# List staging moved from the second gather slot to the tail of the accumulator, with split zeroing and the list spread interleaved with the early KV steps

A Trainium2 kernel in raw Bass, reviewed for correctness before it was run.

## The reference

~~~python
import numpy as np
import jax
import jax.numpy as jnp
def _softmax(x, axis=-1):
    return jax.nn.softmax(x, axis=axis)
def _gelu(x):
    return jax.nn.gelu(x, approximate=True)
def _silu(x):
    return jax.nn.silu(x)
def _sigmoid(x):
    return jax.nn.sigmoid(x)
def _layernorm(x, axis=-1, eps=1e-05):
    m = jnp.mean(x, axis=axis, keepdims=True)
    v = jnp.var(x, axis=axis, keepdims=True)
    return (x - m) / jnp.sqrt(v + eps)
def _scatter_add(tgt, idx, src, axis=0):
    return tgt.at[idx].add(src)
def _segment_sum(src, seg, n):
    return jax.ops.segment_sum(src, seg, n)
kernel_name = 'mk_gps_d1_gnn_r8_06b73c'
def setup_inputs(seed: int=0):
    np.random.seed(seed)
    _w = jnp.asarray
    def _rec_inputs():
        import jax
        import jax.numpy as jnp
        _gk = jax.random.key(seed)
        x = -0.0002117 + 1 * jax.random.normal(jax.random.fold_in(_gk, 1), (12500, 256), jnp.float32)
        src = jax.random.randint(jax.random.fold_in(_gk, 2), (200000,), 0, 12500, jnp.int32)
        dst = jax.random.randint(jax.random.fold_in(_gk, 3), (200000,), 0, 12500, jnp.int32)
        _o = jnp.argsort(dst, stable=True)
        src = src[_o]
        dst = dst[_o]
        return (x, src, dst)
    x, src, dst = _rec_inputs()
    def _L0_gnn_setup():
        import jax, jax.numpy as jnp
        import numpy as np
        N = 12500
        E = 200000
        IN = 256
        H = 4
        C = 64
        key = jax.random.key(seed)
        k1, k2, k3, k4, k5, k6 = jax.random.split(key, 6)
        x = jax.random.normal(k1, (N, IN), dtype=jnp.float32)
        edge_index = jax.random.randint(k2, (2, E), 0, N, dtype=jnp.int64)
        W = jax.random.normal(k3, (IN, H * C), dtype=jnp.float32) * (1.0 / np.sqrt(IN))
        att_src = jax.random.normal(k4, (H, C), dtype=jnp.float32) * 0.1
        att_dst = jax.random.normal(k5, (H, C), dtype=jnp.float32) * 0.1
        bias = jax.random.normal(k6, (H * C,), dtype=jnp.float32) * 0.01
        return {'x': x, 'edge_index': edge_index, 'W': W, 'att_src': att_src, 'att_dst': att_dst, 'bias': bias}
    _L0_gnn_all = _L0_gnn_setup()
    _L0_gnn_in = {k: v for k, v in _L0_gnn_all.items() if k in ('W', 'att_src', 'att_dst', 'bias')}
    del _L0_gnn_all
    def _L0_mix_setup():
        import jax, jax.numpy as jnp
        import numpy as np
        MIDC = 256
        HEADS = 8
        HEADC = MIDC // HEADS
        EPS = 1e-05
        def _ln(x, gamma, beta):
            mu = jnp.mean(x, axis=-1, keepdims=True)
            var = jnp.var(x, axis=-1, keepdims=True)
            return (x - mu) * jax.lax.rsqrt(var + EPS) * gamma + beta
        key = jax.random.key(seed)
        ks = jax.random.split(key, 8)
        B, HW, C = (8, 512, MIDC)
        s = 1.0 / np.sqrt(C)
        return {'x': jax.random.normal(ks[0], (B, HW, C), jnp.float32), 'w_qkv': jax.random.normal(ks[1], (C, 3 * C), jnp.float32) * s, 'b_qkv': jnp.zeros((3 * C,), jnp.float32), 'kln_g': jnp.ones((HEADC,), jnp.float32), 'kln_b': jnp.zeros((HEADC,), jnp.float32), 'vln_g': jnp.ones((HEADC,), jnp.float32), 'vln_b': jnp.zeros((HEADC,), jnp.float32), 'w1': jax.random.normal(ks[2], (C, C), jnp.float32) * s, 'b1': jnp.zeros((C,), jnp.float32), 'w2': jax.random.normal(ks[3], (C, C), jnp.float32) * s, 'b2': jnp.zeros((C,), jnp.float32)}
    _L0_mix_all = _L0_mix_setup()
    _L0_mix_in = {k: v for k, v in _L0_mix_all.items() if k in ('w_qkv', 'b_qkv', 'kln_g', 'kln_b', 'vln_g', 'vln_b', 'w1', 'b1', 'w2', 'b2')}
    del _L0_mix_all
    def _L0_ffn_setup():
        import jax, jax.numpy as jnp
        import numpy as np
        B, S, D = (8, 512, 256)
        H = 4 * D
        CAPACITY = 0.5
        key = jax.random.key(seed)
        ks = jax.random.split(key, 6)
        x = jax.random.normal(ks[0], (B, S, D), dtype=jnp.float32)
        attention_mask = jnp.zeros((B, 1, 1, S), dtype=jnp.float32)
        wr = jax.random.normal(ks[1], (D, 1), dtype=jnp.float32) * 0.02
        br = jnp.zeros((1,), dtype=jnp.float32)
        w1 = jax.random.normal(ks[2], (D, H), dtype=jnp.float32) * 0.02
        b1 = jnp.zeros((H,), dtype=jnp.float32)
        w2 = jax.random.normal(ks[3], (H, D), dtype=jnp.float32) * 0.02
        b2 = jnp.zeros((D,), dtype=jnp.float32)
        return {'x': x, 'attention_mask': attention_mask, 'wr': wr, 'br': br, 'w1': w1, 'b1': b1, 'w2': w2, 'b2': b2}
    _L0_ffn_all = _L0_ffn_setup()
    _L0_ffn_in = {k: v for k, v in _L0_ffn_all.items() if k in ('attention_mask', 'wr', 'br', 'w1', 'b1', 'w2', 'b2')}
    del _L0_ffn_all
    return {'x': x, 'src': src, 'dst': dst, 'L0_gnn_W': _L0_gnn_in['W'], 'L0_gnn_att_src': _L0_gnn_in['att_src'], 'L0_gnn_att_dst': _L0_gnn_in['att_dst'], 'L0_gnn_bias': _L0_gnn_in['bias'], 'L0_mix_w_qkv': _L0_mix_in['w_qkv'], 'L0_mix_b_qkv': _L0_mix_in['b_qkv'], 'L0_mix_kln_g': _L0_mix_in['kln_g'], 'L0_mix_kln_b': _L0_mix_in['kln_b'], 'L0_mix_vln_g': _L0_mix_in['vln_g'], 'L0_mix_vln_b': _L0_mix_in['vln_b'], 'L0_mix_w1': _L0_mix_in['w1'], 'L0_mix_b1': _L0_mix_in['b1'], 'L0_mix_w2': _L0_mix_in['w2'], 'L0_mix_b2': _L0_mix_in['b2'], 'L0_ffn_attention_mask': _L0_ffn_in['attention_mask'], 'L0_ffn_wr': _L0_ffn_in['wr'], 'L0_ffn_br': _L0_ffn_in['br'], 'L0_ffn_w1': _L0_ffn_in['w1'], 'L0_ffn_b1': _L0_ffn_in['b1'], 'L0_ffn_w2': _L0_ffn_in['w2'], 'L0_ffn_b2': _L0_ffn_in['b2']}
def reference(x, src, dst, L0_gnn_W, L0_gnn_att_src, L0_gnn_att_dst, L0_gnn_bias, L0_mix_w_qkv, L0_mix_b_qkv, L0_mix_kln_g, L0_mix_kln_b, L0_mix_vln_g, L0_mix_vln_b, L0_mix_w1, L0_mix_b1, L0_mix_w2, L0_mix_b2, L0_ffn_attention_mask, L0_ffn_wr, L0_ffn_br, L0_ffn_w1, L0_ffn_b1, L0_ffn_w2, L0_ffn_b2):
    import jax
    import jax.numpy as jnp
    def _L0_gnn_ref(x, edge_index, W, att_src, att_dst, bias):
        import jax, jax.numpy as jnp
        import numpy as np
        N = 12500
        E = 200000
        IN = 256
        H = 4
        C = 64
        n = x.shape[0]
        loops = jnp.arange(n, dtype=edge_index.dtype)
        src = jnp.concatenate([edge_index[0], loops])
        dst = jnp.concatenate([edge_index[1], loops])
        xp = (x @ W).reshape(n, H, C)
        a_src = jnp.einsum('nhc,hc->nh', xp, att_src)
        a_dst = jnp.einsum('nhc,hc->nh', xp, att_dst)
        alpha = jax.nn.leaky_relu(a_src[src] + a_dst[dst], negative_slope=0.2)
        amax = jax.ops.segment_max(alpha, dst, num_segments=n)
        amax = jnp.where(jnp.isfinite(amax), amax, 0.0)
        ex = jnp.exp(alpha - amax[dst])
        denom = jax.ops.segment_sum(ex, dst, num_segments=n)
        w = ex / denom[dst]
        msg = xp[src] * w[..., None]
        agg = jax.ops.segment_sum(msg, dst, num_segments=n)
        out = agg.reshape(n, H * C) + bias
        return jax.nn.elu(out)
    def _L0_mix_ref(x, w_qkv, b_qkv, kln_g, kln_b, vln_g, vln_b, w1, b1, w2, b2):
        import jax, jax.numpy as jnp
        import numpy as np
        MIDC = 256
        HEADS = 8
        HEADC = MIDC // HEADS
        EPS = 1e-05
        def _ln(x, gamma, beta):
            mu = jnp.mean(x, axis=-1, keepdims=True)
            var = jnp.var(x, axis=-1, keepdims=True)
            return (x - mu) * jax.lax.rsqrt(var + EPS) * gamma + beta
        B, HW, C = x.shape
        bias = x
        qkv = (x @ w_qkv + b_qkv).reshape(B, HW, HEADS, 3 * HEADC)
        qkv = qkv.transpose(0, 2, 1, 3)
        q, k, v = jnp.split(qkv, 3, axis=-1)
        k = _ln(k, kln_g, kln_b)
        v = _ln(v, vln_g, vln_b)
        kv = jnp.einsum('bhnd,bhne->bhde', k, v) / HW
        out = jnp.einsum('bhnd,bhde->bhne', q, kv)
        out = out.transpose(0, 2, 1, 3).reshape(B, HW, C)
        ret = out + bias
        h = jax.nn.gelu(ret @ w1 + b1, approximate=False)
        return h @ w2 + b2 + bias
    def _L0_ffn_ref(x, attention_mask, wr, br, w1, b1, w2, b2):
        import jax, jax.numpy as jnp
        import numpy as np
        B, S, D = (8, 512, 256)
        H = 4 * D
        CAPACITY = 0.5
        b, s, d = x.shape
        weights = (jnp.einsum('bsd,do->bso', x, wr) + br)[..., 0]
        k = max(1, int(CAPACITY * s))
        kk = k - 1 if k > 1 else 1
        _, idx = jax.lax.top_k(weights, k)
        sel_idx = idx[:, :kk]
        sel = jnp.take_along_axis(x, sel_idx[:, :, None], axis=1)
        h = jax.nn.gelu(jnp.einsum('bkd,dh->bkh', sel, w1) + b1)
        y = jnp.einsum('bkh,hd->bkd', h, w2) + b2
        w_sel = jnp.take_along_axis(weights, sel_idx, axis=1)
        y = y * w_sel[..., None]
        batch_idx = jnp.arange(b)[:, None]
        processed = jnp.zeros_like(x).at[batch_idx, sel_idx].set(y)
        return processed + x
    edge_index = jnp.stack([src, dst])
    xn = _layernorm(x, axis=-1)
    x = x + _L0_gnn_ref(xn, edge_index, L0_gnn_W, L0_gnn_att_src, L0_gnn_att_dst, L0_gnn_bias) + _L0_mix_ref(xn[None], L0_mix_w_qkv, L0_mix_b_qkv, L0_mix_kln_g, L0_mix_kln_b, L0_mix_vln_g, L0_mix_vln_b, L0_mix_w1, L0_mix_b1, L0_mix_w2, L0_mix_b2)[0]
    x = x + _L0_ffn_ref(_layernorm(x, axis=-1)[None], L0_ffn_attention_mask, L0_ffn_wr, L0_ffn_br, L0_ffn_w1, L0_ffn_b1, L0_ffn_w2, L0_ffn_b2)[0]
    return x
_drawn_inputs = setup_inputs
def setup_inputs(seed=0):
    import zlib
    import numpy as np
    out = dict(_drawn_inputs(seed))
    spreads = {'L0_mix_b_qkv': (0.0, 0.1),
     'L0_mix_kln_g': (1.0, 0.6),
     'L0_mix_kln_b': (0.0, 0.446),
     'L0_mix_vln_g': (1.0, 0.6),
     'L0_mix_vln_b': (0.0, 0.401),
     'L0_mix_b1': (0.0, 0.1),
     'L0_mix_b2': (0.0, 0.1),
     'L0_ffn_b1': (0.0, 0.8),
     'L0_ffn_b2': (0.0, 0.8)}
    factors = {'L0_gnn_bias': 8.0, 'L0_ffn_wr': 5.584, 'L0_ffn_w1': 6.265, 'L0_ffn_w2': 5.89}
    for name, (base, spread) in spreads.items():
        noise = np.random.default_rng([zlib.crc32(name.encode()), seed]).standard_normal(out[name].shape)
        drawn = base * np.exp(spread * noise) if base else spread * noise
        out[name] = jnp.asarray(drawn.astype(out[name].dtype))
    for name, factor in factors.items():
        out[name] = (out[name] * factor).astype(out[name].dtype)
    return out
~~~

## The kernel before

This version passed the check below.

Parts that the change does not touch are left out, as marked.

~~~python
import numpy as np
import concourse.bass as bass
from concourse import mybir
from contextlib import ExitStack
FP32 = mybir.dt.float32
BF16 = mybir.dt.bfloat16
I32 = mybir.dt.int32
I16 = mybir.dt.int16
ALU = mybir.AluOpType
ACT = mybir.ActivationFunctionType
AX = mybir.AxisListType.X
P = 128
CT = 32
IT = 2
W = 40
BIG = 1e38
PEN = 2.0 ** 125
FAR = 1e30
def ds(start, size):
    return bass.ds(start, size)
class Chain:
    def __init__(self, eng, sem, base=0):
# ... lines 23 to 27 left out
def gps_kernel(nc, n_nodes, n_edges, x, src, dst, Wg, att_src, att_dst, g_bias, w_qkv, b_qkv, kln_g, kln_b,
               vln_g, vln_b, m_w1, m_b1, m_w2, m_b2, f_wr, f_br, f_w1, f_b1, f_w2, f_b2, out):
    D, HG, HM = 256, 4, 8
    CG, CM = D // HG, D // HM
    FH = 4 * D
    FC = FH // P
    NPAD = x.shape[0]
    NB = NPAD // P
    NP = NB // 2
    EP = src.shape[0]
    NT = EP // P
    ROW = D + 2 * HG
    TR = D + HG
    K_SEL = max(1, int(0.5 * n_nodes)) - 1
    NQ = -(-K_SEL // (2 * P))
    EPS = 1e-5
    TAIL = n_nodes - (NB - 1) * P
    IC = CT // IT
    KB = W + 2
    MAXT = n_edges // P + 1 + W + 2 * NB
    NPRX = -(-(MAXT - CT) // (2 * CT))
    NSB = 2
    NIX = (2 * NPRX + 2) * IC
    NSX = (2 * NPRX + 3) * CT + W
    FIXED = (NP - 1) // 2
    KVC = 2 * FIXED - (NP - 1) // 2 - 2
    NK0 = NP - 2 * KVC
    NKA = 2
    MIX0 = KVC + 2
    FREE = KVC * IC // (W // IT)
    RW = W + 2 * HG + 2
    GB = 7
    NGB = NB // GB
    SS = 32
    SJ = NT // SS
    WW = W + SS - 1
    HT = 4
    LIST_AT, SORT_AT = 4, 18
    FLAT = (0, 16, 32, 48, 64, 80, NB)
    DUMMY = float(NPAD)
    assert NB == 2 * NP and NP % 2 == 1 and NQ % 2 == 1 and n_edges <= EP and NB % GB == 0 and NB > FLAT[-2]
    assert NT == SS * SJ and WW < P and SORT_AT >= LIST_AT + NGB and NIX <= 1024 and FIXED < NPRX and NP == 2 * FIXED + 1 and NB < P - 1
    assert D == 2 * P and KVC % 2 == 0 and W % IT == 0 and 0 < NKA < NK0 and NK0 % 2 == 1
    ctx = ExitStack()
    with ctx:
        def sb(name, shape, dt=FP32):
            return ctx.enter_context(nc.sbuf_tensor(name, shape, dt))
        def sem(name):
            return ctx.enter_context(nc.semaphore(name))
        tab_d = nc.dram_tensor("tab_d", [NPAD + 1, TR], FP32).ap()
        xnT_d = nc.dram_tensor("xnT_d", [NP, P, 2 * 2 * P], FP32).ap()
        pair_d = nc.dram_tensor("pair_d", [EP + P, 2], I32).ap()
        rows_d = nc.dram_tensor("rows_d", [NPAD, RW], FP32).ap()
        accP_d = nc.dram_tensor("accP_d", [(NB + 2) * P, ROW], FP32).ap()
        mix_d = nc.dram_tensor("mix_d", [NP, P, 2 * D], FP32).ap()
        z_d = nc.dram_tensor("z_d", [NP, P, 2 * D], FP32).ap()
        bank = [ctx.enter_context(nc.psum_tensor(f"bank{i}", [P, 512], FP32)) for i in range(8)]
        accf = sb("acc", [P, (NB + 2) * ROW])[:, :]
        acc = accf.rearrange("p (b r) -> p b r", r=ROW)
        iota_f = sb("iota_f", [P, P])
        pcol = sb("pcol", [P, 1])
# ... lines 89 to 102 left out
        G = sb("G", [P, 2, CT, ROW])
        sidx = sb("sidx", [P, 2, CT], I32)
        rs = bank[6][:, 256:320].rearrange("p (a t g) -> p a t g", a=2, t=2)
        zb = sb("zb", [P, P], BF16)
        KVW = 2 * (2 * D + 2)
# ... lines 108 to 113 left out
        NV = 2 * HG
        nv = sb("nv", [P, 2, IC, NV])
        WORK = 800
        work = sb("work", [P, WORK])
        o = [0]
        def piece(n, p=P):
            a = work[0:p, o[0]:o[0] + n]
            o[0] += n
            return a
        U1, U2, U4, U3 = CT * HG, IC * HG, HG, IC * HG
        U = piece(U1 + U2 + U4 + U3)
        We = bank[6][:, 0:U1 + U2 + U4]
        GW = HG * (IC + 1)
        penF = piece(GW + 1)
        L0, fw, bw = piece(GW), piece(GW), piece(GW)
        mI = piece(IC * HG)
        sng = piece(1)
        assert o[0] <= WORK
        o[0] = 0
        hm, hs = piece(HG), piece(HG)
        hU = piece(HT * HG + 2 * HG)
        hW = piece(HT * HG + HG)
        hoff = piece(1)
        hval, hidxF = piece(HT), piece(HT)
        hsum = piece(ROW)
        tix, hidx = piece(1).bitcast(I32), piece(HT).bitcast(I32)
        hwin = piece(2 * HT).bitcast(I32)
        assert o[0] <= WORK
        Gf = G[:, :, :, :].rearrange("p a t r -> p (a t r)")
        stg = Gf[:, CT * ROW:CT * ROW + NB * W].rearrange("p (b w) -> p b w", w=W)
        go = [0]
        def gpiece(n):
            a = Gf[:, go[0]:go[0] + n]
            go[0] += n
            return a
        bar = sem("bar")
        ld_w, ld_kv, ld_s, iota_done = sem("ld_w"), sem("ld_kv"), sem("ld_s"), sem("iota_done")
        vch, same_ready, pos_ready = sem("vch"), sem("same_ready"), sem("pos_ready")
        pair_in, pair_ready, pair_out = sem("pair_in"), sem("pair_ready"), sem("pair_out")
        ix_dve, ix_pe = sem("ix_dve"), sem("ix_pe")
        tile_ready, win_used, rows_done = sem("tile_ready"), sem("win_used"), sem("rows_done")
        win_in = [sem("win_in0"), sem("win_in1"), sem("win_in2")]
        row_out, dummy_ready, dummy_out = sem("row_out"), sem("dummy_ready"), sem("dummy_out")
        x_in = [sem(f"x_in{s}") for s in range(4)]
        vnm, xr_ready, ns_ready = sem("vnm"), sem("xr_ready"), sem("ns_ready")
        x_var, x_std, xn_ready, xn_T, xt_ready, xp_ready, row_ready = (
            sem("x_var"), sem("x_std"), sem("xn_ready"), sem("xn_T"), sem("xt_ready"), sem("xp_ready"), sem("row_ready"))
        vln = sem("vln")
        tab_out = [sem(f"tab_out{s}") for s in range(4)]
        xt_out = [sem(f"xt_out{s}") for s in range(4)]
        stg_in = [sem(f"stg_in{g}") for g in range(len(FLAT) - 1)]
        node_in, flat_done, flat_step = sem("node_in"), sem("flat_done"), sem("flat_step")
        sidx_ready, nv_ready = sem("sidx_ready"), sem("nv_ready")
        rows_in = [sem("rows_in0"), sem("rows_in1")]
        u_ready, w_ready, g_ready = (
            sem("u_ready"), sem("w_ready"), sem("g_ready"))
        vfac = sem("vfac")
        xtk_in, oe_used, sum_added = sem("xtk_in"), sem("oe_used"), sem("sum_added")
        vck, vkv = sem("vck"), sem("vkv")
        kv_mm, kv_biased, kv_sq, kv_var, kv_std, kv_norm, kv_acc = (
            sem("kv_mm"), sem("kv_biased"), sem("kv_sq"), sem("kv_var"), sem("kv_std"), sem("kv_norm"), sem("kv_acc"))
        acc_out, acc_ready, own_in = sem("acc_out"), sem("acc_ready"), [sem(f"own_in{s}") for s in range(4)]
        vhv, vho, tix_ready, hwin_in, hidx_ready, hrow_in, hu_ready, hw_ready, heavy_done = (
            sem("vhv"), sem("vho"), sem("tix_ready"), sem("hwin_in"), sem("hidx_ready"), sem("hrow_in"), sem("hu_ready"),
            sem("hw_ready"), sem("heavy_done"))
        pace = sem("pace")
        mw_in, mw_pe, mw_dve = sem("mw_in"), sem("mw_pe"), sem("mw_dve")
        xtm_in, xm_ld, mix_out = ([sem(f"{n}{s}") for s in (0, 1)] for n in ("xtm_in", "xm_ld", "mix_out"))
# ... lines 182 to 201 left out
        def settled(eng, semaphore, value):
            eng.wait_ge(semaphore, value)
            eng.sem_inc(pace, 1)
        def barrier(eng, n):
            eng.drain().then_inc(bar, 1)
# ... lines 207 to 221 left out
        pr_s, pr_d = gpiece(NT).bitcast(I32), gpiece(NT).bitcast(I32)
        assert go[0] <= 2 * CT * ROW
        ao = [0]
        def apiece(n):
            a = accf[:, ao[0]:ao[0] + n]
            ao[0] += n
            return a
# ... lines 229 to 263 left out
        pr_end = apiece(2).bitcast(I32)
        drow = apiece(TR)
        assert ao[0] <= (NB + 2) * ROW
        x_v = x.rearrange("(q t p) n -> q p t n", t=2, p=P)
        tab_v = tab_d[0:NPAD].rearrange("(q t p) n -> q p t n", t=2, p=P)
# ... lines 269 to 271 left out
        rows_v = rows_d.rearrange("(b p) w -> p b w", p=P)
        def slot(q):
            return (q + NK0) % 2
        R2 = (NP - 1) // 2
        R4 = (NP - 4) // 4
# ... lines 277 to 292 left out
        def mpiece(n):
            a = accf[:, mo[0]:mo[0] + n]
            mo[0] += n
            return a
# ... lines 297 to 308 left out
        sc1 = mpiece(8).rearrange("p (s t k) -> p s t k", s=2, t=2)
        assert mo[0] <= FREE * ROW
        xtm = (xtk, shared[:, 0:2 * D].rearrange("p (k n) -> p k n", k=2))
        ubank, dbank = (bank[3], bank[7]), (bank[4], bank[0])
# ... lines 313 to 323 left out
        rec, wrc = (gpiece(4 * HG).rearrange("p (s t h) -> p s t h", s=2, t=2) for _ in range(2))
        assert go[0] <= 2 * CT * ROW
        def load_mix(sp):
            wv = w_qkv.rearrange("(c p) (h n) -> p c h n", p=P, h=HM)
# ... lines 328 to 344 left out
        MW = 16 * (4 + 2 * (1 + P // CM) + 2 * (P // CM) + 2 + 3)
# ... lines 346 to 563 left out
        GP = 14
# ... lines 565 to 576 left out
        def threshold_dve(dve, lk):
# ... lines 578 to 598 left out
            KTH = 9
# ... lines 600 to 725 left out
        RF = (NQ - 1) // 2
# ... lines 727 to 802 left out
        def ffn_act(act):
            a = nc.scalar
            act.wait_ge(f_in, 64)
            def body(q, s, first):
                for j in range(FC // 2):
                    act.wait_ge(f_up, 4 * q + j + 1)
                    if j == 0 and not first:
                        act.wait_ge(f_down, q - 1)
                    for f in (2 * j, 2 * j + 1):
# ... lines 812 to 820 left out
        def ffn_dve(dve, lk):
            v = nc.vector
            dve.wait_ge(f_in, 64)
            KFF = 3
# ... lines 825 to 829 left out
            def body(q, s, r, more=True):
# ... lines 831 to 840 left out
                v.sem_inc(f_y, 1)
                assert ck.n == KFF
            keep_z(0, 0)
            keep_z(1, 1)
# ... lines 845 to 850 left out
        def load_blocks(eng, kind, first, n):
            eng.sem_inc(pace, 1)
            _, regs = nc.values_load_multi_w_load_instructions(itab[0:1, ds(first, n)], engines=[kind], min_val=0, max_val=NB,
                                                                skip_runtime_bounds_check_because="block tables hold no other values")
            return regs
        def load_limits(eng):
            eng.sem_inc(pace, 1)
            pairs = eng.value_load(itab[0:1, MI0:MI0 + 1], min_val=FIXED + 1, max_val=NPRX)
            return pairs
        def load_heavy(eng):
            eng.sem_inc(pace, 1)
            lo = eng.value_load(itab[0:1, MI0 + 1:MI0 + 2], min_val=0, max_val=NB)
            hi = eng.value_load(itab[0:1, MI0 + 2:MI0 + 3], min_val=1, max_val=NB + 1)
            n = eng.value_load(itab[0:1, MI0 + 3:MI0 + 4], min_val=1, max_val=EP)
            return lo, hi, n
        @block.sync
        def _(sp):
# ... lines 868 to 879 left out
            sp.wait_ge(pair_ready, 1)
            sp.dma_start(pair_d[0:EP].rearrange("(p t) k -> p t k", p=P), pr).then_inc(pair_out, 16)
            sp.dma_start(pair_d[EP:EP + P], pr_end).then_inc(pair_out, 16)
            sp.dma_start(tab_d[NPAD:NPAD + 1], drow[0:1, :]).then_inc(dummy_out, 16)
            def store_rows(q, s):
                settled(sp, xr_ready, q + 1)
                sp.dma_start(tab_v[q], xrow[:, s, :, 0:TR]).then_inc(tab_out[s], 16)
            def store_turned(q, s):
                settled(sp, xt_ready, q + 1)
# ... lines 889 to 900 left out
            for q in range(4 * R4 - 1, NP + 3):
                if q + 4 < NP:
                    settled(sp, xn_ready, q + 1)
                    load_x(q + 4, q % 4)
                if q < NP:
                    store_turned(q, q % 4)
                store_rows(q - 3, (q - 3) % 4)
            for s in range(4):
                sp.wait_ge(xt_out[s], 16 * ((NP - s + 3) // 4))
            def load_xt(q):
                sp.dma_start(xtk, xnT_d[ds(q, 1)].rearrange("a p (k n) -> p (a k) n", k=2)).then_inc(xtk_in, 16)
            load_xt(0)
            for q in range(1, NKA + 1):
                sp.wait_ge(kv_mm, 2 * q)
                load_xt(q)
            sp.wait_ge(row_out, 16 * NB)
            sp.sem_inc(pace, 1)
            for g, (lo, hi) in enumerate(zip(FLAT, FLAT[1:])):
                sp.dma_start(stg[:, lo:hi, :], rows_v[:, lo:hi, 0:W]).then_inc(stg_in[g], 16)
                if g == 1:
                    sp.dma_start(nodeP[:, 0:NB, :], rows_v[:, :, W:RW]).then_inc(node_in, 16)
            for q in range(NKA + 1, NK0 + 1):
                sp.wait_ge(kv_mm, 2 * q)
                load_xt(q)
            sp.sem_inc(pace, 1)
            pairs = load_limits(sp)
            stored = sp.alloc_register("stored")
            sp.reg_mov(stored, 1)
            sp.sem_inc(acc_out, 16)
            def store_block(b):
                n = nc.snap(stored, engines=[mybir.EngineType.SP], min_val=1, max_val=4 * NB)
                sp.dma_start(accP_v[ds(b, 1)].rearrange("a p r -> p (a r)"), acc[:, ds(b, 1), :].rearrange("p a r -> p (a r)")).then_inc(acc_out, 16)
                sp.reg_mov(stored, n + 1)
            def landed():
                sp.wait_ge(acc_out, nc.snap(stored, engines=[mybir.EngineType.SP], min_val=1, max_val=4 * NB) * 16)
                sp.sem_inc(pace, 1)
            def load_turned(m, k):
                sp.dma_start(xtm[k], xnT_d[ds(m, 1)].rearrange("a p (k n) -> p (a k) n", k=2)).then_inc(xtm_in[k], 16)
            def load_raw(m, k):
                sp.dma_start(xm[:, k], x_v[ds(m, 1)].rearrange("a p t n -> p (a t) n")).then_inc(xm_ld[k], 16)
            def keep_sums(c, s, u, mode, following=0):
                for j in range({"kv": 2, "kv_last": 1}.get(mode, 0)):
                    settled(sp, kv_mm, 4 * c + 2 * (NK0 + j) + 2)
                    load_xt(2 * c + (NK0 + j + 1))
                if mode == "fold0":
                    sp.wait_ge(kv_acc, NP + 1)
# ... lines 947 to 954 left out
                landed()
                lo = sp.value_load(itab[0:1, ds(ST0 + 2 * c, 1)], min_val=0, max_val=NB + 1)
                hi = sp.value_load(itab[0:1, ds(ST0 + 2 * c + 1, 1)], min_val=1, max_val=NB + 2)
                with sp.Fori(lo, hi) as b:
                    b = nc.s_assert_within(b, 0, NB + 1, skip_runtime_bounds_check_because="block tables hold no other values")
                    store_block(b)
# ... lines 961 to 989 left out
            sp.wait_ge(acc_out, total * 16)
            sp.sem_inc(pace, 1)
            sp.wait_ge(heavy_done, 1)
            sp.sem_inc(pace, 1)
            lo, hi, _ = load_heavy(sp)
            with sp.Fori(lo, hi) as b:
                store_block(nc.s_assert_within(b, 0, NB, skip_runtime_bounds_check_because="block tables hold no other values"))
            total = nc.snap(stored, engines=[mybir.EngineType.SP], min_val=1, max_val=4 * NB)
# ... lines 998 to 1006 left out
        def _(pool):
# ... lines 1008 to 1010 left out
            pool.wait_ge(tile_ready, 1)
            pool.wait_ge(pair_out, 32)
            for k in range(NGB):
                if k >= 3:
# ... lines 1015 to 1026 left out
            for s in range(4):
                pool.wait_ge(tab_out[s], 16 * ((NP - s + 3) // 4))
            pool.wait_ge(dummy_out, 16)
            pool.sem_inc(pace, 1)
            def gather(c, s, wait_free):
                pool.wait_ge(sidx_ready, c + 1)
                pool.sem_inc(pace, 1)
                for t in range(CT):
                    if wait_free and t % 4 == 0:
                        pool.wait_ge(oe_used, IC * (c - 2) + t // IT + 2)
                        pool.sem_inc(pace, 1)
                    g.indirect_dma_start(
                        out=G[:, s, t, 0:TR], out_offset=None, in_=tab_d,
                        in_offset=bass.IndirectOffsetOnAxis(ap=sidx[:, s, t:t + 1], axis=0)).then_inc(rows_in[s], 16)
            pairs = load_limits(pool)
            gather(0, 0, False)
            pool.wait_ge(flat_done, len(FLAT) - 1)
            gather(1, 1, False)
            with pool.Fori(1, FIXED) as r:
                gather(2 * r, 0, True)
                gather(2 * r + 1, 1, True)
            gather(2 * FIXED, 0, True)
            with pool.Fori(FIXED, pairs) as r:
                gather(2 * r + 1, 1, True)
                gather(2 * r + 2, 0, True)
            lo, hi, nwin = load_heavy(pool)
            done = pool.alloc_register("heavy_seen")
            pool.reg_mov(done, 0)
            with pool.Fori(lo, hi) as b:
                with pool.Fori(0, nwin) as w:
                    n = nc.snap(done, engines=[mybir.EngineType.Pool], min_val=0, max_val=1 << 20)
                    pool.wait_ge(tix_ready, n + 1)
                    pool.sem_inc(pace, 1)
                    g.indirect_dma_start(out=hwin, out_offset=None, in_=pair_d,
                                         in_offset=bass.IndirectOffsetOnAxis(ap=tix, axis=0)).then_inc(hwin_in, 16)
                    pool.wait_ge(hidx_ready, n + 1)
                    pool.sem_inc(pace, 1)
                    for t in range(HT):
                        g.indirect_dma_start(out=G[:, 0, t, 0:TR], out_offset=None, in_=tab_d,
                                             in_offset=bass.IndirectOffsetOnAxis(ap=hidx[:, t:t + 1], axis=0)).then_inc(hrow_in, 16)
                    pool.reg_mov(done, n + 1)
# ... lines 1068 to 1072 left out
        def _(dve):
# ... lines 1074 to 1090 left out
            v.memset(drow[0:1, 0:D], 0.0)
            v.memset(drow[0:1, D:TR], -FAR)
            dve.wait_ge(pair_in, 16)
            v.tensor_copy(pr[:, :, 0], pr_s)
# ... lines 1095 to 1141 left out
            def stats(q):
# ... lines 1143 to 1146 left out
                ln(last)
                v.sem_inc(pace, 1)
                for t in (0, 1):
                    last = v.bn_aggr(stat[:, 2 * q + t, :], bst[:, 6 * t:6 * t + 6])
# ... lines 1151 to 1187 left out
            def keys():
# ... lines 1189 to 1194 left out
                lk(v.tensor_scalar(key, key, 0.0, None, ALU.max))
                dve.wait_ge(pair_out, 32)
                lk(v.tensor_tensor(oneh.rearrange("p (k b) -> p k b", b=NB), key[:, None, :].to_broadcast([P, KB, NB]),
                                   iota_w[:, 0:KB, None].to_broadcast([P, KB, NB]), ALU.is_equal))
# ... lines 1199 to 1255 left out
            def item_blocks():
                dve.wait_ge(ix_pe, 5)
                H = NIX // 2
# ... lines 1259 to 1264 left out
                n = 2 * NPRX + 1
                lo, hi = first[:, 0:n], first[:, 1:n + 1]
                pend = srow[0:1, 2 * n:3 * n]
                two = srow[0:1, 0:2 * n].rearrange("p (c k) -> p c k", k=2)
                lk(v.tensor_tensor(pend, lo, hi, ALU.is_equal))
                lk(v.tensor_scalar(two[:, :, 0], lo, -1.0, float(NB + 1), ALU.mult, ALU.add))
                lk(v.tensor_scalar(two[:, :, 1], hi, -1.0, float(NB + 2), ALU.mult, ALU.add))
                for k in (0, 1):
                    lk(v.tensor_tensor(two[:, :, k], two[:, :, k], pend, ALU.mult))
                lk(v.tensor_tensor(two[:, :, 0], two[:, :, 0], lo, ALU.add))
                lk(v.tensor_tensor(two[:, :, 1], two[:, :, 1], hi, ALU.add))
                lk(v.tensor_copy(itab[0:1, ST0:ST0 + 2 * n], srow[0:1, 0:2 * n]))
            events = {}
# ... lines 1278 to 1314 left out
            mIh = mI.rearrange("p (i h) -> p h i", h=HG)
            def stage(c, s):
                v.tensor_copy(sidx[:, s, :], sidxF[:, ds(c * CT, CT)]).then_inc(sidx_ready, 1)
            for s in (0, 1):
                v.memset(kv_at[s].rearrange("p a (k n) -> p (a k) n", k=2)[:, :, D:D + 1], 1.0)
# ... lines 1320 to 1327 left out
            def reduce_squares(q, s, free, kk):
                dve.wait_ge(kv_norm, free)
                for t in (0, 1):
                    dve.wait_ge(kv_sq, 2 * q + t + 1)
                    kk(v.tensor_reduce(rs[:, s, t, :], qbank[t][:, :].rearrange("p (g n) -> p g n", n=CM), AX, ALU.add))
                    v.sem_inc(kv_var, 1)
                v.tensor_scalar(rs[:, s], rs[:, s], 1.0 / CM, EPS, ALU.mult, ALU.add).then_inc(kv_var, 1)
            def norm_kv(q, s, roots, kk):
                dve.wait_ge(kv_std, roots)
                kk(v.tensor_scalar(sng, block_base[:, ds(2 * q + 1, 1)], pcol[:, :], float(n_nodes), ALU.add, ALU.is_lt))
                kk(v.reciprocal(rs[:, s], rs[:, s]))
                kk(v.tensor_scalar(rs[:, s, 1, :], rs[:, s, 1, :], sng, None, ALU.mult))
                for t in (0, 1):
                    part = halves(kv_at[s][:, t, :]).rearrange("p k (g n) -> p k g n", n=CM)
                    last = v.tensor_tensor(part, part, rs[:, s, t, :].rearrange("p (k g) -> p k g", k=2)[:, :, :, None].to_broadcast([P, 2, 8, CM]), ALU.mult)
                last.then_inc(kv_norm, 1)
            KKV, KC = 5, 8
            kk = Chain(dve, vkv)
            def first_kv(lo, hi):
                for q in range(lo, hi):
                    add_bias(q, slot(q), max(q, 1))
                    if q > lo:
                        norm_kv(q - 1, slot(q - 1), q, kk)
                    reduce_squares(q, slot(q), max(q - 1, 0), kk)
                norm_kv(hi - 1, slot(hi - 1), hi, kk)
            first_kv(0, NKA)
            for s in range(4):
                dve.wait_ge(tab_out[s], 16 * ((NP - s + 3) // 4))
                dve.wait_ge(xt_out[s], 16 * ((NP - s + 3) // 4))
            v.memset(accf, 0.0)
            dve.wait_ge(row_out, 16 * NB)
            v.memset(G[:, 0, :, TR:ROW], 0.0)
            dve.wait_ge(flat_done, 1)
            stage(0, 0)
            dve.wait_ge(flat_done, 2)
            stage(1, 1)
            first_kv(NKA, NK0)
            dve.wait_ge(flat_done, len(FLAT) - 1)
            lk(v.memset(G[:, 1, :, TR:ROW], 0.0))
            assert kk.n == KKV * NK0
            def weigh(c, s, ck):
                gs = G[:, s, :, D:TR]
                pair = gs.rearrange("p (i k) h -> p h i k", k=IT)
                self_, dst_ = nv[:, s, :, 0:HG], nv[:, s, :, HG:NV]
                v.tensor_copy(penFh[:, :, 1:], penI[:, None, ds(c * IC, IC)].to_broadcast([P, HG, IC]))
                ck(v.tensor_tensor(L0h[:, :, 1:], pair[:, :, :, 0], pair[:, :, :, 1], ALU.max))
                v.tensor_tensor_scan(fw, penF[:, 0:GW], L0, -PEN, ALU.add, ALU.max)
                ck(v.tensor_tensor_scan(bw[:, ::-1], penF[:, 1:GW + 1][:, ::-1], L0[:, ::-1], -PEN, ALU.add, ALU.max))
                ck(v.tensor_tensor(mIh, fwh[:, :, 1:], bwh[:, :, 1:], ALU.max))
                dve.wait_ge(nv_ready, c + 1)
                ck(v.tensor_tensor(mI3, mI3, self_, ALU.max))
                v.tensor_tensor(Uv, gs.rearrange("p (i k) h -> p i k h", k=IT), dst_[:, :, None, :].to_broadcast([P, IC, IT, HG]), ALU.add)
                v.tensor_tensor(u2, self_, dst_, ALU.add)
                ck(v.tensor_tensor(u4, L0h[:, :, 0], dst_[:, 0, :], ALU.add))
# ... lines 1382 to 1388 left out
            def scale_rows(c, s):
                dve.wait_ge(w_ready, c + 1)
                v.tensor_copy(G[:, s, :, D:TR], W1)
                own = G[:, s, :, TR:ROW].rearrange("p (i k) h -> p i k h", k=IT)[:, :, 0, :]
                v.scalar_tensor_tensor(own, penI[:, ds(c * IC, IC)][:, :, None].to_broadcast([P, IC, HG]), -1.0 / PEN, W2, ALU.mult, ALU.mult)
                gm = G[:, s, :, 0:D].rearrange("p t (h n) -> p t h n", h=HG)
# ... lines 1395 to 1410 left out
                v.tensor_tensor(a, a, bank[1 + i % NSB][:, 0:ROW], ALU.add).then_inc(sum_added, 1)
            def add_mixed(m, k):
                dve.wait_ge(t3_ready, m + 1)
                dve.wait_ge(m_down, m + 3)
                v.tensor_tensor(xm[:, k], xm[:, k], dbank[k][:, :].rearrange("p (t n) -> p t n", t=2), ALU.add).then_inc(mix_ready, 1)
            def edge_step(c, s, u, mode):
                at = load_blocks(dve, mybir.EngineType.DVE, c * IC, IC)
                q = 2 * c + NK0
                with_kv = mode == "kv"
                ck, kk = Chain(dve, vck, KC * c), Chain(dve, vkv, KKV * q)
                if with_kv:
                    add_bias(q, 0, q)
                for m, k in pairs_in(c, mode):
                    v.tensor_copy(sc1[:, k], stat[:, ds(2 * m, 2), :]).then_inc(sc_ready, 1)
                dve.wait_ge(rows_in[s], 16 * CT * u + 16 * CT)
                dve.wait_ge(flat_done, len(FLAT) - 1)
                stage(c + 2, s)
                weigh(c, s, ck)
                if with_kv:
                    add_bias(q + 1, 1, q + 1)
                    dve.wait_ge(w_ready, c + 1)
                    reduce_squares(q, 0, q - 1, kk)
                gm = scale_rows(c, s)
                scale_group(gm, 0)
                scale_group(gm, 1)
                rescale(c, at[0])
                for i in range(IC):
                    if i % 2 == 0 and i // 2 + 2 < CT // 4:
                        scale_group(gm, i // 2 + 2)
                    add_sum(c, i, at[i])
                    if with_kv and i == 11:
                        reduce_squares(q + 1, 1, q, kk)
                    if with_kv and i == 13:
                        norm_kv(q, 0, c + NK0 + 1, kk)
                    if with_kv and i == 14:
                        norm_kv(q + 1, 1, c + NK0 + 1, kk)
                if mode == "fold0":
                    mix_weights_dve(dve, lk)
                if mode == "fold1":
                    mix_weights_dve2(dve, lk)
                for m, k in pairs_in(c, mode):
                    add_mixed(m, k)
                assert ck.n == KC, ck.n
                assert not with_kv or kk.n == 2 * KKV, kk.n
            pairs = load_limits(dve)
            chunks(dve, pairs, edge_step)
            lo, hi, nwin = load_heavy(dve)
            done, begun = dve.alloc_register("heavy_seen"), dve.alloc_register("heavy_begun")
            dve.reg_mov(done, 0)
            dve.reg_mov(begun, 0)
            KHV, KHO = 17, 3
            gs = G[:, 0, 0:HT, D:TR]
            h1 = hU[:, 0:HT * HG].rearrange("p (t h) -> p t h", h=HG)
            hold, hnew = hU[:, HT * HG:HT * HG + HG], hU[:, HT * HG + HG:]
# ... lines 1465 to 1467 left out
            dve.wait_ge(sum_added, pairs_ * (2 * IC) + IC + NSB)
            v.sem_inc(pace, 1)
            for s in (0, 1):
                dve.wait_ge(mix_out[s], 16 * (FIXED + 1 - s))
            lk(v.memset(G[:, 0, 0:HT, TR:ROW], 0.0))
            with dve.Fori(lo, hi) as b:
                b = nc.s_assert_within(b, 0, NB, skip_runtime_bounds_check_because="block tables hold no other values")
                row = nodeP[:, ds(b, 1), :].rearrange("p a k -> p (a k)")
# ... lines 1476 to 1478 left out
                n_of = nc.snap(begun, engines=[mybir.EngineType.DVE], min_val=0, max_val=NB)
                v.memset(hsum[:, 0:TR], 0.0)
                v.memset(hsum[:, TR:ROW], 1.0).then_inc(vho, 1)
                dve.wait_ge(vho, 2 * n_of + 1)
                v.tensor_copy(a, hsum).then_inc(vho, 1)
                dve.wait_ge(vho, 2 * n_of + 2)
                v.sem_inc(pace, 1)
                dve.reg_mov(begun, n_of + 1)
                v.sem_inc(pace, 1)
                with dve.Fori(0, nwin) as w:
                    n = nc.snap(done, engines=[mybir.EngineType.DVE], min_val=0, max_val=1 << 20)
# ... lines 1490 to 1518 left out
                    hk(v.tensor_tensor(a, a, hsum, ALU.add))
                    assert hk.n == KHV, hk.n
                    dve.reg_mov(done, n + 1)
            v.sem_inc(heavy_done, 1)
# ... lines 1523 to 1527 left out
        def _(act):
# ... lines 1529 to 1532 left out
            def norm(q):
# ... lines 1534 to 1536 left out
                for t in (0, 1):
                    last = a.activation(xn[:, q % 2, t, :], xin[:, q % 4, t, :], ACT.Identity,
                                        bias=stat[:, 2 * q + t, 0:1], scale=stat[:, 2 * q + t, 1:2])
                last.then_inc(xn_ready, 1)
            def turned(q):
# ... lines 1542 to 1563 left out
            node_rows(NP - 1)
            def square(q, s):
                for t in (0, 1):
                    act.wait_ge(kv_biased, 2 * q + t + 1)
                    if not isinstance(q, int) or q:
                        act.wait_ge(kv_var, 3 * q + t - 1)
                    a.activation(halves(qbank[t][:, :]), halves(kv_at[s][:, t, :]), ACT.Square).then_inc(kv_sq, 1)
            def root(q, part):
                act.wait_ge(kv_var, 3 * q + 4)
                a.activation(part, part, ACT.Sqrt).then_inc(kv_std, 1)
            def first_kv(lo, hi):
                for q in range(lo, hi):
                    square(q, slot(q))
                    root(q, rs[:, slot(q)])
            first_kv(0, NKA)
            act.wait_ge(row_out, 16 * NB)
            act.sem_inc(pace, 1)
            fk = Chain(act, flat_step)
            for g, (lo, hi) in enumerate(zip(FLAT, FLAT[1:])):
                at = nc.values_load_multi_w_load_instructions(itab[0:1, FB0 + lo:FB0 + hi], engines=[mybir.EngineType.Activation],
                                                              min_val=0, max_val=NSX - W)[1]
                act.wait_ge(stg_in[g], 16)
                for k in range(hi - lo):
                    fk(a.copy(sidxF[:, ds(at[k], W)], stg[:, lo + k, :]))
                act.sem_inc(flat_done, 1)
            def node_terms(c, s):
                at = load_blocks(act, mybir.EngineType.Activation, c * IC, IC)
                for i in range(IC):
                    last = a.copy(nv[:, s, i, :], nodeP[:, ds(at[i], 1), 0:NV].rearrange("p a k -> p (a k)"))
                last.then_inc(nv_ready, 1)
            act.wait_ge(node_in, 16)
            act.sem_inc(pace, 1)
            node_terms(0, 0)
            first_kv(NKA, NK0)
            def hidden(m, k):
                act.wait_ge(m_up, m + 1)
                act.wait_ge(m_down, m + 1)
                for f in (0, 1):
                    last = a.activation(hT[:, k, f, :], ubank[k][:, f * D:f * D + D], ACT.Gelu, bias=bm[:, f:f + 1])
                last.then_inc(m_act, 1)
            def scale_x(m, k, c):
                act.wait_ge(xm_ld[k], 16 * (c - MIX0) + 16)
                act.wait_ge(sc_ready, m + 1)
                for t in (0, 1):
                    last = a.activation(xm[:, k, t, :], xm[:, k, t, :], ACT.Identity, bias=sc1[:, k, t, 0:1], scale=sc1[:, k, t, 1:2])
                last.then_inc(t3_ready, 1)
            def edge_act(c, s, u, mode):
                q = 2 * c + NK0
                if mode == "kv":
                    square(q, 0)
                act.wait_ge(u_ready, c + 1)
                a.activation(We, U[:, 0:U1 + U2 + U4], ACT.Exp).then_inc(w_ready, 1)
                if mode == "kv":
                    square(q + 1, 1)
                if mode == "kv":
                    root(q + 1, rs)
                for m, k in pairs_in(c, mode):
                    hidden(m, k)
                for m, k in pairs_in(c, mode):
                    scale_x(m, k, c)
                node_terms(c + 1, 1 - s)
            chunks(act, load_limits(act), edge_act)
            lo, hi, nwin = load_heavy(act)
            done = act.alloc_register("heavy_seen")
            act.reg_mov(done, 0)
            with act.Fori(lo, hi) as b:
                with act.Fori(0, nwin) as w:
                    n = nc.snap(done, engines=[mybir.EngineType.Activation], min_val=0, max_val=1 << 20)
# ... lines 1632 to 1638 left out
        def _(pe):
# ... lines 1640 to 1662 left out
            def blocks_of_items():
                pe.wait_ge(ix_dve, 5)
                H = NIX // 2
# ... lines 1666 to 1692 left out
            pe.wait_ge(rows_done, NGB)
            pe.sem_inc(pace, 1)
            pe.sem_inc(sum_added, NSB)
            pe.sem_inc(kv_acc, 1)
# ... lines 1697 to 1718 left out
            def sum_item(c, s, i):
                if i % 2 == 0:
                    pe.wait_ge(g_ready, CT // 4 * c + i // 2 + 1)
                pe.wait_ge(sum_added, IC * c + i + 1)
                for k in range(IT):
# ... lines 1724 to 1741 left out
            def edge_pe(c, s, u, mode):
                q = 2 * c + NK0
                if mode == "kv":
                    kv_product(q)
# ... lines 1746 to 1777 left out
def kernel(**inputs):
# ... lines 1779 to 1794 left out
    args = [nc.dram_tensor(k, a.shape, mybir.dt.from_np(a.dtype), kind="ExternalInput").ap() for k, a in arrays.items()]
    out = nc.dram_tensor("out", (npad, x.shape[1]), FP32, kind="ExternalOutput").ap()
# ... lines 1797 to 1800 left out
~~~

## The change

The per-block edge lists used to be staged in gather slot 1, so the second gather had to wait until every list was spread. The change stages them in the last blocks of the accumulator, which the edge sums need only later, so both gathers can start early. VectorE clears the accumulator below `LATE`, and ScalarE clears the tail once the lists are spread and signals `late_zero`. ScalarE's list spreading is interleaved with the remaining early KV squares and roots, and `stage(c + 2, s)` moves later in the edge step.

~~~diff
--- before.py
+++ after.py
@@ -64,8 +64,9 @@
     HT = 4
     LIST_AT, SORT_AT = 4, 18
     FLAT = (0, 16, 32, 48, 64, 80, NB)
     DUMMY = float(NPAD)
+    assert NKA == 2 and NK0 == 5 and len(FLAT) == 7
     assert NB == 2 * NP and NP % 2 == 1 and NQ % 2 == 1 and n_edges <= EP and NB % GB == 0 and NB > FLAT[-2]
     assert NT == SS * SJ and WW < P and SORT_AT >= LIST_AT + NGB and NIX <= 1024 and FIXED < NPRX and NP == 2 * FIXED + 1 and NB < P - 1
     assert D == 2 * P and KVC % 2 == 0 and W % IT == 0 and 0 < NKA < NK0 and NK0 % 2 == 1
     ctx = ExitStack()
@@ -139,9 +140,10 @@
         tix, hidx = piece(1).bitcast(I32), piece(HT).bitcast(I32)
         hwin = piece(2 * HT).bitcast(I32)
         assert o[0] <= WORK
         Gf = G[:, :, :, :].rearrange("p a t r -> p (a t r)")
-        stg = Gf[:, CT * ROW:CT * ROW + NB * W].rearrange("p (b w) -> p b w", w=W)
+        LATE = NB + 2 - -(-NB * W // ROW)
+        stg = accf[:, LATE * ROW:LATE * ROW + NB * W].rearrange("p (b w) -> p b w", w=W)
         go = [0]
         def gpiece(n):
             a = Gf[:, go[0]:go[0] + n]
             go[0] += n
@@ -161,9 +163,9 @@
         vln = sem("vln")
         tab_out = [sem(f"tab_out{s}") for s in range(4)]
         xt_out = [sem(f"xt_out{s}") for s in range(4)]
         stg_in = [sem(f"stg_in{g}") for g in range(len(FLAT) - 1)]
-        node_in, flat_done, flat_step = sem("node_in"), sem("flat_done"), sem("flat_step")
+        node_in, flat_done, flat_step, late_zero = sem("node_in"), sem("flat_done"), sem("flat_step"), sem("late_zero")
         sidx_ready, nv_ready = sem("sidx_ready"), sem("nv_ready")
         rows_in = [sem("rows_in0"), sem("rows_in1")]
         u_ready, w_ready, g_ready = (
             sem("u_ready"), sem("w_ready"), sem("g_ready"))
@@ -912,8 +914,10 @@
             load_xt(0)
             for q in range(1, NKA + 1):
                 sp.wait_ge(kv_mm, 2 * q)
                 load_xt(q)
+            sp.wait_ge(dummy_out, 16)
+            sp.wait_ge(pair_out, 32)
             sp.wait_ge(row_out, 16 * NB)
             sp.sem_inc(pace, 1)
             for g, (lo, hi) in enumerate(zip(FLAT, FLAT[1:])):
                 sp.dma_start(stg[:, lo:hi, :], rows_v[:, lo:hi, 0:W]).then_inc(stg_in[g], 16)
@@ -1039,9 +1043,8 @@
                         out=G[:, s, t, 0:TR], out_offset=None, in_=tab_d,
                         in_offset=bass.IndirectOffsetOnAxis(ap=sidx[:, s, t:t + 1], axis=0)).then_inc(rows_in[s], 16)
             pairs = load_limits(pool)
             gather(0, 0, False)
-            pool.wait_ge(flat_done, len(FLAT) - 1)
             gather(1, 1, False)
             with pool.Fori(1, FIXED) as r:
                 gather(2 * r, 0, True)
                 gather(2 * r + 1, 1, True)
@@ -1353,18 +1356,17 @@
             first_kv(0, NKA)
             for s in range(4):
                 dve.wait_ge(tab_out[s], 16 * ((NP - s + 3) // 4))
                 dve.wait_ge(xt_out[s], 16 * ((NP - s + 3) // 4))
-            v.memset(accf, 0.0)
             dve.wait_ge(row_out, 16 * NB)
             v.memset(G[:, 0, :, TR:ROW], 0.0)
+            v.memset(G[:, 1, :, TR:ROW], 0.0)
             dve.wait_ge(flat_done, 1)
             stage(0, 0)
+            v.memset(accf[:, 0:LATE * ROW], 0.0)
             dve.wait_ge(flat_done, 2)
             stage(1, 1)
             first_kv(NKA, NK0)
-            dve.wait_ge(flat_done, len(FLAT) - 1)
-            lk(v.memset(G[:, 1, :, TR:ROW], 0.0))
             assert kk.n == KKV * NK0
             def weigh(c, s, ck):
                 gs = G[:, s, :, D:TR]
                 pair = gs.rearrange("p (i k) h -> p h i k", k=IT)
@@ -1422,18 +1424,19 @@
                     add_bias(q, 0, q)
                 for m, k in pairs_in(c, mode):
                     v.tensor_copy(sc1[:, k], stat[:, ds(2 * m, 2), :]).then_inc(sc_ready, 1)
                 dve.wait_ge(rows_in[s], 16 * CT * u + 16 * CT)
-                dve.wait_ge(flat_done, len(FLAT) - 1)
-                stage(c + 2, s)
                 weigh(c, s, ck)
                 if with_kv:
                     add_bias(q + 1, 1, q + 1)
                     dve.wait_ge(w_ready, c + 1)
                     reduce_squares(q, 0, q - 1, kk)
                 gm = scale_rows(c, s)
                 scale_group(gm, 0)
                 scale_group(gm, 1)
+                dve.wait_ge(flat_done, len(FLAT) - 1)
+                stage(c + 2, s)
+                dve.wait_ge(late_zero, 1)
                 rescale(c, at[0])
                 for i in range(IC):
                     if i % 2 == 0 and i // 2 + 2 < CT // 4:
                         scale_group(gm, i // 2 + 2)
@@ -1578,24 +1581,33 @@
             first_kv(0, NKA)
             act.wait_ge(row_out, 16 * NB)
             act.sem_inc(pace, 1)
             fk = Chain(act, flat_step)
-            for g, (lo, hi) in enumerate(zip(FLAT, FLAT[1:])):
+            def spread_lists(g):
+                lo, hi = FLAT[g], FLAT[g + 1]
                 at = nc.values_load_multi_w_load_instructions(itab[0:1, FB0 + lo:FB0 + hi], engines=[mybir.EngineType.Activation],
                                                               min_val=0, max_val=NSX - W)[1]
                 act.wait_ge(stg_in[g], 16)
                 for k in range(hi - lo):
                     fk(a.copy(sidxF[:, ds(at[k], W)], stg[:, lo + k, :]))
                 act.sem_inc(flat_done, 1)
+            spread_lists(0)
+            spread_lists(1)
             def node_terms(c, s):
                 at = load_blocks(act, mybir.EngineType.Activation, c * IC, IC)
                 for i in range(IC):
                     last = a.copy(nv[:, s, i, :], nodeP[:, ds(at[i], 1), 0:NV].rearrange("p a k -> p (a k)"))
                 last.then_inc(nv_ready, 1)
-            act.wait_ge(node_in, 16)
-            act.sem_inc(pace, 1)
-            node_terms(0, 0)
-            first_kv(NKA, NK0)
+            for g in range(2, len(FLAT) - 1):
+                if g < NK0:
+                    square(g, slot(g))
+                    root(g, rs[:, slot(g)])
+                spread_lists(g)
+                if g == 3:
+                    act.wait_ge(node_in, 16)
+                    act.sem_inc(pace, 1)
+                    node_terms(0, 0)
+            a.activation(accf[:, LATE * ROW:], accf[:, LATE * ROW:], ACT.Copy, scale=0.0).then_inc(late_zero, 1)
             def hidden(m, k):
                 act.wait_ge(m_up, m + 1)
                 act.wait_ge(m_down, m + 1)
                 for f in (0, 1):
~~~

## The check

The check is the build for the chip, then a run in the instruction-level simulator with its race detector on. The run must end, and the outputs must be finite and agree with the reference within bounds. The ways it can end:

A. it passes
B. a data race: two accesses to the same memory (SBUF, PSUM or DRAM) that nothing orders, a PSUM bank conflict among them
C. a semaphore race: a wait that different increments can meet, or an increment or clear that is not ordered with a wait and can change what the wait sees
D. deadlock or hang: instructions wait on each other for ever, whether the build finds the cycle, the simulator stops, or the run times out
E. NaN or inf turns up in an output or on the way
F. wrong values: finite, but they differ from the reference by more than the check allows
G. a read of memory that was never written or still holds another tile's data, or an access out of bounds
H. the build refuses the kernel: no space, an operand or instruction that the hardware rules do not allow, or a check of the builder such as low-precision accumulation
I. the chip stops the program with an error

## The review, before the run

**Sizes.** 12500 nodes give NB = 98 and NP = 49. ROW = 264, TR = 260, W = 40. `stg` needs 98·40 = 3920 columns, and ceil(3920/264) = 15, so LATE = 85. The tail is columns 22440 to 26400, 3960 in all. `stg` fills 22440 to 26360, which leaves 40 columns that it never covers. They are columns 224 to 263 of block NB+1 = 99.

**Least trusted: the tail clear.** The old `v.memset(accf, 0.0)` wrote zeros whatever was there. The new one covers only `accf[:, 0:LATE * ROW]`. The rest is cleared by `a.activation(accf[:, LATE * ROW:], accf[:, LATE * ROW:], ACT.Copy, scale=0.0)`. That instruction reads its input and multiplies by zero. The Trainium skill's "ScalarE: Activation LUTs" page gives the operation as func(scale·in + bias), and 0·NaN is NaN.

The question is whether columns 26360 to 26400 were written earlier.
- The last setup piece before `assert ao[0] <= (NB + 2) * ROW` is `drow = apiece(TR)`.
- It ends at or before 26400 and is 260 wide, so every earlier piece ends at or before 26140.
- The 40 columns therefore belong to `drow` or to nothing.
- `drow` is written only as `drow[0:1, ...]`, on partition 0.
- `mpiece` stays below FREE·ROW with FREE = 22·16//20 = 17, so it does not reach them.

Partitions 1 to 127 of these columns thus appear never written in any shown line. The simulator holds NaN there, and ScalarE reads it and writes NaN back. Only a hidden alias or an earlier wide memset could close this.

The damage may not reach the result. Item blocks run 0..NB, so block NB+1 is only the stand-in that SP stores when a chunk completes no block. NaN would go to `accP_d` but probably not to `out`. A check of intermediate values still stops at the activation.

**Reuse of the tail by `stg`.** SP now waits for `dummy_out` 16, `pair_out` 32 and `row_out` 16·NB. These cover `drow`, `pr_end`, `pr` and the row stores. SP has also waited for all `xt_out`, but not for `tab_out`. If `xrow` lies above column 22440, its last stores could race with the `stg` loads. The layout is hidden, so this stays a smaller risk.

**Ordering around `late_zero`.** Every `stg_in[g]` is waited for before its copies. `fk` is the chain the old version used for these copies, and the clear follows them on the same engine. DVE waits `late_zero` ≥ 1 before `rescale`, so no sum touches blocks 85 to 99 earlier. It is incremented once and only tested with ≥ 1, so the loops are safe.

**Gather slot 1.** `pr_s` and `pr_d` take 2·1568 columns of G. Slot 1's TR:ROW columns are cleared before `stage(1, 1)`, and `gather(1, 1)` waits `sidx_ready` 2. Gathers write only 0:TR. Safe.

**`sidx` reuse.** `stage(c + 2, s)` still follows the wait on `rows_in[s]`, so the gather has finished with its indices. It still waits for `flat_done` 6. Safe.

**Deadlock.** ACT spreads groups 0 and 1 before `square(2)`. DVE needs `flat_done` 2 before `first_kv(2, 5)`. The loop runs KV steps 2, 3 and 4 and spreads groups 2 to 5, giving six `flat_done` increments. `node_terms(0, 0)` runs at g = 3, so `nv_ready` reaches 1. DVE's first `w_ready` wait needs ACT past the clear, and nothing in that path waits for DVE's edge step. No cycle.

**KV counts.** The order of `square` and `root` per q is unchanged, as are `kv_var` 3q+4 and `kv_std`. NK0 = 49 − 44 = 5 and FLAT has 7 entries, so the new assert holds.

**Builder and numerics.** 3960 columns fit one ScalarE access. The staged list values are finite, so zero scale clears them correctly.

Chances: A 0.20, B 0.10, C 0.01, D 0.03, E 0.46, F 0.03, G 0.15, H 0.02, I 0.00.

Forecast: E.

## The result

The version read memory that it had not written, or went out of bounds.

~~~text
RuntimeError: Attempt to read data for sbuf tensor acc (id: 6) accessed memory that's partially uninitialized
~~~

## The repair

A later version passed the same check. Against the failing version:

~~~diff
--- before.py
+++ after.py
@@ -1600,19 +1600,20 @@
             for g in range(2, len(FLAT) - 1):
                 if g < NK0:
                     square(g, slot(g))
                     root(g, rs[:, slot(g)])
                 spread_lists(g)
                 if g == 3:
                     act.wait_ge(node_in, 16)
                     act.sem_inc(pace, 1)
                     node_terms(0, 0)
-            a.activation(accf[:, LATE * ROW:], accf[:, LATE * ROW:], ACT.Copy, scale=0.0).then_inc(late_zero, 1)
+            late = accf[:, LATE * ROW:].rearrange("p (k n) -> p k n", n=ROW // 3)
+            a.copy(late, zb[:, None, 0:ROW // 3].to_broadcast([P, (NB + 2 - LATE) * 3, ROW // 3])).then_inc(late_zero, 1)
             def hidden(m, k):
                 act.wait_ge(m_up, m + 1)
                 act.wait_ge(m_down, m + 1)
                 for f in (0, 1):
                     last = a.activation(hT[:, k, f, :], ubank[k][:, f * D:f * D + D], ACT.Gelu, bias=bm[:, f:f + 1])
                 last.then_inc(m_act, 1)
             def scale_x(m, k, c):
                 act.wait_ge(xm_ld[k], 16 * (c - MIX0) + 16)
                 act.wait_ge(sc_ready, m + 1)
~~~

## Why

The fault is the new clear of the accumulator's tail:

`a.activation(accf[:, LATE * ROW:], accf[:, LATE * ROW:], ACT.Copy, scale=0.0)`

It uses the tail as its own input. A scale of 0.0 does not remove the read, so every column from `LATE * ROW` to the end must have been written before.

Not every column had been. With NB = 98, W = 40 and ROW = 264, `LATE` is 100 − ceil(3920/264) = 100 − 15 = 85. The activation reads columns 22440 to 26399, which is 15·264 = 3960 columns. `stg` holds only `NB * W` = 3920 of them, so its DMA loads end at column 26359. The rounding up to whole blocks leaves 40 columns, 26360 to 26399, that no list load reaches.

The other users of `acc` in the printed code do not fill them.
- The setup pieces end with `drow = apiece(TR)`, under `assert ao[0] <= (NB + 2) * ROW`. Every earlier piece therefore ends at or before 26400 − 260 = 26140.
- `drow` is the only setup piece that can reach the 40 columns, and the printed writes to it are `v.memset(drow[0:1, 0:D], 0.0)` and `v.memset(drow[0:1, D:TR], -FAR)`, on partition 0 only.
- The mix pieces stay below `FREE * ROW` = 17·264 = 4488.
- VectorE's clear now stops at `accf[:, 0:LATE * ROW]`, and `rescale` comes after `late_zero`.

Before the change `v.memset(accf, 0.0)` covered the whole tensor without reading it. That write was lost when the clear was split.

So when ScalarE reaches the clear, 3920 columns are written and 40 are not, at least on partitions 1 to 127. That fits "sbuf tensor acc (id: 6) accessed memory that's partially uninitialized". The message gives neither instruction nor columns. The repair, which changes only this statement and passes, points to it.

In the repair, the line that cures is `a.copy(late, zb[:, None, 0:ROW // 3].to_broadcast(...))`. Its input is `zb`, so `acc` is only an output. The shape covers the tail exactly: 15·3 = 45 runs of 88 columns, 3960 in all. The `late` rearrange only gives the output that three-dimensional form, and 88 columns fit inside the 128 of `zb`. The `.then_inc(late_zero, 1)` is unchanged. This is a cure: the 40 columns become zero whatever they held, as the old memset made them. It rests on `zb` holding zeros, whose fill is in a left-out part; the pass supports that.

The moved waits, the earlier second gather, the interleaved list spreading and the later `stage(c + 2, s)` are the same in the passing version. They have nothing to do with the message.

Not settled: where `drow` lies exactly, and whether the 40 columns would have changed `out`. They are columns 224 to 263 of block NB + 1 = 99. DVE's `load_blocks` allows block numbers only up to NB, so the edge sums do not use block 99. SP stores it as the stand-in range that `item_blocks` builds when `lo` equals `hi`. The readers of `accP_d` are left out.

## On a chip

Possibly: the Trainium skill's "ScalarE: Activation LUTs" page gives the result as func(scale * in + bias), so a leftover NaN or infinity would make the product NaN, not zero, while a finite leftover would become zero. What Copy returns for a NaN is not stated there. By the code, such a value would sit in block NB + 1, which the edge sums do not touch. Nothing shown says what these bytes hold on a chip at that moment, or that the value would reach `out`.

## The review in hindsight

The review named the cause: the statement, the 40 columns, and why `drow` cannot have filled them beyond partition 0. It then chose E and gave G only 0.15.

The step that went wrong is "The simulator holds NaN there, and ScalarE reads it and writes NaN back." It followed the value through the multiplication, and "A check of intermediate values still stops at the activation" then counted the stop as a NaN finding. The review had just found that, by the shown lines, the instruction reads bytes never written. The operand `accf[:, LATE * ROW:]` is a read before any product exists, so a check on the read stops it first, and the tool reported a refused read of `acc`. Its finding on written columns called for G.

Its worry that the `stg` loads might race with the last stores out of `xrow` was not borne out. The repair leaves those waits alone, and the version with it passed with the race detector on.

## What to carry to other kernels

Multiplying a float region by zero in place is a read of that region, unlike a memset or a copy from a zero tile. When a change replaces such a write, count the columns written before against the columns read, on every partition.
When a buffer's size is rounded up to whole blocks, look at the remainder: the loads may fill only the exact size, while a clear covers the rounded one.
If an instruction reads bytes that nothing wrote, expect that the simulator may stop at the read, as it did here, before any NaN is judged.
